# A change to a kernel

A Trainium2 kernel in raw Bass. Each change is traced through the code before it is run; then its result is given, and at the end why.

## The inputs

The reference program's inputs, by name, type and shape:

~~~text
x: float32 [1024, 512]
src: int32 [32768]
dst: int32 [32768]
L0_gnn_weight: float32 [512, 512]
L0_gnn_bias: float32 [512]
L0_ffn_Wg: float32 [512, 8]
L0_ffn_bg: float32 [8]
L0_ffn_W1: float32 [8, 512, 256]
L0_ffn_b1: float32 [8, 256]
L0_ffn_W2: float32 [8, 256, 512]
L0_ffn_b2: float32 [8, 512]
L0_ffn_Ws1: float32 [512, 256]
L0_ffn_bs1: float32 [256]
L0_ffn_Ws2: float32 [256, 512]
L0_ffn_bs2: float32 [512]
L1_gnn_weight: float32 [8, 512, 512]
L1_gnn_bias: float32 [512]
L1_ffn_weight: float32 [512, 512]
~~~

## The kernel

This version passes the check below. Parts that the changes do not touch are left out, as marked.

~~~python
from contextlib import ExitStack
import concourse.bass as bass
from concourse import mybir
F32 = mybir.dt.float32
F32R = mybir.dt.float32r
BF16 = mybir.dt.bfloat16
I32 = mybir.dt.int32
U32 = mybir.dt.uint32
ALU = mybir.AluOpType
ACT = mybir.ActivationFunctionType
AX_X = mybir.AxisListType.X
ABSMAX = bass.bass_isa.ReduceOp.absmax
MAX = bass.bass_isa.ReduceOp.max
P = 128
N = 1024
D = 512
NB = N // P
KD = D // P
# ... lines 19 to 22 left out
NW = N // WD
SH = P // WD
SL = N // SH
# ... lines 26 to 28 left out
DPT = N // TILES
# ... lines 30 to 40 left out
HALVES = N // 512
# ... lines 42 to 45 left out
TOP = 2
CHUNKS = TOP * NB
BLKS = (TOP * N + NR * (P - 1)) // P
# ... lines 49 to 51 left out
XS, YS = 5, 3
# ... lines 53 to 56 left out
EARLY = NB // 2
# ... lines 58 to 74 left out
def build(nc, x_in, src_in, dst_in, w0_in, bias0_in, wg_in, bg_in, w1_in, b1_in, bs1_in, w2_in, b2_in,
          wc_in, bias1_in, wf_in, out):
    ctx = ExitStack()
    with ctx:
        base = (nc.sbuf_base + 31) // 32 * 32
        def at(name, shape, dt, offset):
            return nc.alloc_sbuf_tensor_at(name, shape, dt, offset=base + int(offset * KB))
        def sem(name):
            return ctx.enter_context(nc.semaphore(name))
        AT = at("AT", [P, NB, N], F32R, 0)
        xT_hi = at("xT_hi", [P, KD, N], F32R, 32)
        xT_lo = at("xT_lo", [P, KD, N], F32R, 48)
        x = at("x", [P, NB, D], F32, 64)
        U = 80
        xh = at("xh", [P, 2, D], F32, 200)
# ... lines 90 to 97 left out
        chosen = at("chosen", [P, CHUNKS + 1, NR], BF16, 205.5625)
# ... lines 99 to 119 left out
        number_i = at("number_i", [P, 2], I32, 206.21875)
        number_mod = at("number_mod", [P, 1], F32, 206.40625)
        spare_row = at("spare_row", [P, BLKS], F32, 207.75)
        pair = at("pair", [P, 5, NB], F32, 207.5)
        expert = at("expert", [BR, BLKS + 1], F32, 207.65625)
        iota8 = at("iota8", [P, 8], F32, 206.90625)
        A = at("A", [P, NB, N], F32, U + 0)
        S = at("S", [P, NB, N], F32R, U + 64)
        B = at("B", [P, NB, N], BF16, U + 32)
        y = at("y", [P, NB, D], F32, U + 48)
        y_hi = at("y_hi", [P, NB, D], F32R, U + 0)
        y_lo = at("y_lo", [P, NB, D], F32R, U + 16)
        w0_raw = at("w0_raw", [P, KD, D], F32, U + 96)
        w0_hi = at("w0_hi", [P, KD, D], F32R, U + 104)
        w0_lo = at("w0_lo", [P, KD, D], F32R, U + 112)
# ... lines 135 to 152 left out
        bias0 = at("bias0", [P, D], F32, U + 94)
# ... lines 154 to 175 left out
        ws2_raw = at("ws2_raw", [P, FB, D], F32, U + 116)
        h_raw = at("h_raw", [P, FB, N], F32, U + 104)
        ws1_hi = at("ws1_hi", [P, KD, F], F32R, U + 56)
        ws1_lo = at("ws1_lo", [P, KD, F], F32R, U + 60)
        h_hi = at("h_hi", [P, FB, N], F32R, U + 96)
        h_lo = at("h_lo", [P, FB, N], F32R, U + 104)
        xrows = at("xrows", [P, XROWS, D], F32, U + 48)
        b12_raw = at("b12_raw", [BR, F + D], F32, U + 32)
        b12 = at("b12", [BR, F + D], F32R, 200)
        to_row = at("to_row", [P, BLKS], U32, 203)
        from_row = at("from_row", [P, BLKS], U32, 203.125)
        spread = at("spread", [P, P, 2], BF16, 203.25)
        places = at("places", [1, BLKS], I32, 203.75)
        picks = at("picks", [BR, BLKS + 1], F32R, 203.875)
        xb_hi = at("xb_hi", [P, 2, D], F32R, 32)
        xb_lo = at("xb_lo", [P, 2, D], F32R, 36)
        hb = at("hb", [P, 2, F], F32, 40)
        hb_hi = at("hb_hi", [P, 2, F], F32R, 42)
        hb_lo = at("hb_lo", [P, 2, F], F32R, 44)
        xs = at("xs", [P, XS, D], F32, 46)
# ... lines 196 to 202 stand in the diff
        ids = at("ids", [P, CHUNKS, 2, BLKS], BF16, T + 5)
        gate = at("gate", [P, NB, 8], F32, T + 7)
        top8 = at("top8", [P, NB, 8], F32, T + 7.25)
        top8i = at("top8i", [P, NB, 8], U32, T + 7.5)
        topi = at("topi", [P, TOP, NB], F32, T + 7.75)
        pos = at("pos", [P, CHUNKS, NR], F32, T + 8)
        own_pos = at("own_pos", [P, CHUNKS, NR], F32, T + 8.5)
        cnt_i = at("cnt_i", [P, 2, NR], I32, T + 9)
        slot = at("slot", [P, CHUNKS], F32, T + 9.125)
        slot_i = at("slot_i", [P, 3, CHUNKS], I32, T + 9.25)
        slot_b = at("slot_b", [P, 2, CHUNKS], BF16, T + 9.5)
        idf = at("idf", [P, 2, BLKS], F32, T + 9.75)
        begun = at("begun", [BR, BLKS, NR], F32, T + 10)
        begun_n = at("begun_n", [BR, BLKS], F32, T + 11)
        moved = at("moved", [1, BLKS], F32, T + 11.25)
        wc_hi = [at(f"wc_hi{i}", [P, KD, D], F32R, U + (0, 96)[i]) for i in range(2)]
        wc_lo = [at(f"wc_lo{i}", [P, KD, D], F32R, U + (8, 104)[i]) for i in range(2)]
        wc_raw = at("wc_raw", [P, KD, D], F32, U + 112)
        wc_raw0 = at("wc_raw0", [P, KD, D], F32, U + 8)
        bs = [at(f"b{i}", [P, NB, D], F32, U + 32 - 16 * i) for i in range(2)]
        c_hi = [at("c_hi0", [P, NB, D], F32R, U + 48), at("c_hi1", [P, NB, D], F32R, 64)]
        c_lo = [at("c_lo0", [P, NB, D], F32R, U + 64), at("c_lo1", [P, NB, D], F32R, U + 80)]
        xr = at("xr", [P, NB, D], F32, 64)
        bias1 = at("bias1", [P, D], F32, U + 80)
        deg_row = at("deg_row", [1, N], F32, U + 92)
        xhT = at("xhT", [P, KD, N], F32, U + 32)
        xq = at("xq", [P, KD, N], BF16, U + 84)
        wq = at("wq", [P, KD, D], BF16, U + 0)
        qtmp_w = [[at(f"qtmp_w{c}{n}", [P, 1, D], F32, U + 4 + 6 * c + 2 * n) for n in range(3)] for c in range(2)]
        qtmp_x = [[at(f"qtmp_x{c}{n}", [P, KD, 2 * P], F32, U + (4, 48)[c] + 4 * n) for n in range(3)] for c in range(2)]
        scaled_out = at("scaled_out", [P, ADDED_BY_DMA, D], F32, U + 60)
        amax_wide = at("amax_wide", [P, P], F32, U + 68)
        bank = [ctx.enter_context(nc.psum_tensor(f"bank{i}", [P, 512], F32)) for i in range(8)]
        x_spill = nc.dram_tensor("x_spill", [P, NB, D], F32, kind="Internal").ap()
        at_dram = nc.dram_tensor("at_dram", [P, NB, N], F32, kind="Internal").ap()
        x_dram = nc.dram_tensor("x_dram", [N, D], F32, kind="Internal").ap()
        y_dram = nc.dram_tensor("y_dram", [TOP * N + BLKS * P, D], F32, kind="Internal").ap()
        edges_in = sem("edges_in")
        x_ld = [sem(f"x_ld{m}") for m in range(NB)]
# ... lines 242 to 289 left out
        onehots_ready = sem("onehots_ready")
        ids_done = sem("ids_done")
# ... lines 292 to 307 left out
        h_done = sem("h_done")
        relu_done = sem("relu_done")
        hhi_done = sem("hhi_done")
        hlo_done = sem("hlo_done")
        gathered = [sem(f"gathered{i}") for i in range(XS)]
# ... lines 313 to 323 left out
        shared_done = sem("shared_done")
# ... lines 325 to 335 left out
        wc_ld = sem("wc_ld")
        wchi_done = sem("wchi_done")
# ... lines 338 to 341 left out
        b_done = sem("b_done")
# ... lines 343 to 376 left out
        def _(sp):
            sp.dma_start(dst_i[:, :], dst_in).then_inc(edges_in, 16)
            sp.dma_start(src_i[:, :], src_in).then_inc(edges_in, 16)
            for m in range(NB):
                sp.dma_start(x[:, m, :], x_in[m * P:(m + 1) * P, :]).then_inc(x_ld[m], 16)
# ... lines 382 to 410 left out
            def store_rows(m):
                sp.wait_ge(ln_norm, NB + m + 1)
                sp.dma_start(x_dram[m * P:(m + 1) * P, :], normed(1, m)).then_inc(rows_stored, 16)
# ... lines 414 to 423 left out
            sp.wait_ge(exp_hi_done, 4)
            load_expert(5)
            load_expert(7)
            def load_cheb(s):
                sp.wait_ge(wchi_done, s)
                sp.wait_ge(wclo_done, s)
                src = wc_in[s] if isinstance(s, int) else wc_in[bass.ds(s, 1), :, :].rearrange("e a b -> (e a) b")
                sp.dma_start(wc_raw[:, :, :], src.rearrange("(k p) n -> p k n", p=P)).then_inc(wc_ld, 16)
            for i in range(AT_RING):
                sp.wait_ge(at_stored[i], 16 * 2 * NB // AT_RING)
            for part in range(2):
                sp.wait_ge(yb_done, (NB, 2 * NB + 1)[part])
                for k in range(part * NB // 2, (part + 1) * NB // 2):
                    sp.dma_start(AT[:, k, :].bitcast(F32), at_dram[:, k, :]).then_inc(at_back, 16)
            sp.wait_ge(yb_done, 2 * NB + 2)
            sp.dma_start(wc_raw0[:, :, :], wc_in[0].rearrange("(k p) n -> p k n", p=P)).then_inc(wc_ld, 16)
# ... lines 440 to 452 stand in the diff
            sp.wait_ge(wclo_done, KC)
            sp.dma_start(wc_raw[:, :, :], wf_in.rearrange("(k p) n -> p k n", p=P)).then_inc(wc_ld, 16)
            sp.wait_ge(spilled, 16 * NB)
            sp.wait_ge(prop_done, (KC - 2) * NB)
            sp.dma_start(xr[:, :, :], x_spill).then_inc(x_back, 16)
            sp.dma_start(bias1[:, :], bias1_in.partition_broadcast(P)).then_inc(bias1_ld, 16)
            for m in range(ADDED_BY_DMA):
                sp.wait_ge(b_done, NB * (KC - 1) + m + 1)
                sp.dma_start(out[m * P:(m + 1) * P, :], bs[1][:, m, :]).then_inc(residual_stored, 16)
            for m in range(ADDED_BY_DMA, NB):
                sp.wait_ge(out_ready, m - ADDED_BY_DMA + 1)
                sp.dma_start(out[m * P:(m + 1) * P, :], bs[1][:, m, :]).then_inc(stored, 16)
            sp.wait_ge(residual_stored, 16 * ADDED_BY_DMA)
            sp.wait_ge(out_added, 16 * ADDED_BY_DMA)
            sp.wait_ge(stored, 16 * (NB - ADDED_BY_DMA))
        @block.gpsimd
        def _(pool):
# ... lines 470 to 499 left out
            iota(spare_row[:, :], [[P, BLKS]], TOP * N + 1, 1, consts)
            iota(number_i[:, 0:1], [[0, 1]], 0, 1, consts)
# ... lines 502 to 516 left out
            def ln_rows(i, m):
                pool.wait_ge(ln_var, NB * i + m + 1)
                link(nc.gpsimd.tensor_scalar(veps[:, i, m:m + 1], meanvar[:, i, m, 1:2], EPS, None, ALU.add))
                link(nc.gpsimd.tensor_tensor(rstd[:, i, m:m + 1], veps[:, i, m:m + 1], nhalf[:, 0:1], ALU.pow))
                nc.gpsimd.tensor_scalar(shift[:, i, m:m + 1], meanvar[:, i, m, 0:1], rstd[:, i, m:m + 1], -1.0,
                                        ALU.mult, ALU.mult).then_inc(ln_rstd, 1)
            def split_lo(out_lo, raw, hi, done):
                nc.gpsimd.tensor_tensor(out_lo, raw, hi.bitcast(F32), ALU.subtract).then_inc(done, 1)
            def x_biased(m):
                pool.wait_ge(ln_norm, m + 1)
                nc.gpsimd.tensor_tensor(x[:, m, :], x[:, m, :], bias0[:, :], ALU.add).then_inc(xb_ready, 1)
# ... lines 528 to 535 left out
            for m in range(NB):
                pool.wait_ge(s_rows, m + 1)
                d = S[:, m, m * P:(m + 1) * P]
                link(nc.gpsimd.tensor_scalar(degs[:, DEG0, m:m + 1], degs[:, ROWSUM, m:m + 1], 1.0, None, ALU.add))
                nc.gpsimd.tensor_tensor(degs[:, DINV0, m:m + 1], degs[:, DEG0, m:m + 1], nhalf[:, 0:1], ALU.pow).then_inc(dinv0_ready, 1)
                nc.gpsimd.tensor_tensor(d, d.bitcast(F32), ident[:, :], ALU.add).then_inc(s_ready, 1)
                if 2 <= m < 5:
                    x_biased(m + 3)
            pool.wait_ge(s_rows, NB)
            nc.gpsimd.memset(b12_raw[:, :], 0.0).then_inc(b12_zero, 1)
            for m in range(NB):
                ln_rows(1, m)
            def gather(b):
                if b >= XS:
                    pool.wait_ge(xb_turned, b - XS + 1)
                nc.gpsimd.indirect_dma_start(xs[:, b % XS, :], None, x_dram, bass.IndirectOffsetOnAxis(from_row[:, b:b + 1], 0))\
                    .then_inc(gathered[b % XS], 16)
            def scatter(b):
# ... lines 554 to 560 stand in the diff
            for b in range(XS - 1):
                gather(b)
            pool.wait_ge(gathered[XS - 1], 16)
            gather(XS - 1)
            for b in range(BLKS + BEHIND):
                if b + XS < BLKS:
                    gather(b + XS)
                if b >= BEHIND:
                    scatter(b - BEHIND)
                if 2 * NB + 3 <= b - BEHIND:
                    c = b - BEHIND - (2 * NB + 3)
                    nc.gpsimd.memset(bs[1][:, 2 * c:2 * c + 2, :], 0.0).then_inc(b_zero, 1)
            def cheb_lo(s, i):
                pool.wait_ge(wchi_done, s + 1)
                split_lo(wc_lo[i][:, :, :], wc_raw[:, :, :], wc_hi[i][:, :, :], wclo_done)
            for m in range(NB):
                ln_rows(2, m)
# ... lines 578 to 580 left out
            with pool.Fori(0, 3) as t:
                for i in range(2):
                    cheb_lo(2 * t + i + 2, i)
            pool.wait_ge(x_back, 16)
            pool.wait_ge(bias1_ld, 16)
            def xr_biased(m):
                nc.gpsimd.tensor_tensor(xr[:, m, :], xr[:, m, :], bias1[:, :], ALU.add).then_inc(xr_ready, 1)
# ... lines 588 to 596 left out
            for m in range(ADDED_BY_DMA):
                pool.wait_ge(fp8_scaled, m + 1)
                nc.gpsimd.dma_start(out[m * P:(m + 1) * P, :], scaled_out[:, m, :], accum_op=ALU.add).then_inc(out_added, 16)
        @block.scalar
        def _(act):
            def copy(out_ap, in_ap, done, scale=1.0):
                nc.scalar.activation(out_ap, in_ap, ACT.Copy, scale=scale).then_inc(done, 1)
# ... lines 604 to 614 left out
            def turn_hi(i, m):
                act.wait_ge(ln_turned, NB * i + m + 1)
                copy(xT_hi[:, :, m * P:(m + 1) * P],
                     bank[turn_bank(i, m)][:, :].rearrange("p (k n) -> p k n", k=KD), ln_hi)
            act.wait_ge(w0_ld, 16)
            copy(w0_hi[:, :, :], w0_raw[:, :, :], w0_split)
            def counted(g):
                act.wait_ge(win_done, g + 1)
                counts = bank[g % 3][:, :].rearrange("p (d h) -> p h d", h=SH)
                dsts = slice(g * 512 // SH, (g + 1) * 512 // SH)
                nc.scalar.activation(B[:, :, dsts], counts, ACT.Sign).then_inc(win_kept, 1)
                copy(A[:, :, dsts], counts, win_kept)
            def placed(k, banks):
                for q in range(2):
# ... lines 629 to 632 left out
                    nc.scalar.activation(at_stage[:, n % AT_RING, :], bank[banks[q]][:, :], ACT.Copy,
# ... lines 634 to 637 left out
            for kt in range(NB):
# ... lines 639 to 644 left out
                turn_hi(0, kt)
# ... lines 646 to 668 left out
            def hidden(j):
                act.wait_ge(h_done, j + 1)
                f, cols = j % FB, slice(j // FB * 512, j // FB * 512 + 512)
                nc.scalar.activation(h_raw[:, f, cols], bank[GCN_BANKS[j]][:, :], ACT.Relu, bias=bs1T[:, f:f + 1]).then_inc(relu_done, 1)
                act.wait_ge(relu_done, j + 1)
# ... lines 674 to 676 left out
            for m in range(NB + 1):
                if m == XROWS:
                    act.wait_ge(rows_stored, 16 * XROWS)
                if m < NB:
                    normalise(1, m, x[:, m, :])
                if 6 <= m < NB:
                    hidden(m - 6)
                if m:
                    turn_hi(1, m - 1)
                if m == 1:
                    shared_hi(ws2_hi[:, :, :], ws2_raw[:, :, :], 2)
                    shared_hi(ws1_hi[:, :, :], ws1_raw[:, :, :], 2)
                if m == 3:
                    act.wait_ge(b12_ld, 64)
                    copy(b12[:, :], b12_raw[:, :], b12_hi_done)
            expert_hi(2)
            hidden(2)
            hidden(3)
# ... lines 695 to 700 stand in the diff
                    act.wait_ge(xw_done, NB * (s - 1))
                copy(wc_hi[i][:, :, :], (wc_raw0 if isinstance(s, int) and s == 0 else wc_raw)[:, :, :], wchi_done)
            def block_hi(b):
                act.wait_ge(xb_turned, b + 1)
                copy(xb_hi[:, b % 2, :], bank[6 + b % 2][:, :], xb_hi_done)
            block_hi(0)
            block_hi(1)
            for b in range(BLKS):
                act.wait_ge(hb_done, b + 1)
                nc.scalar.activation(hb[:, b % 2, :], bank[(0, 3)[b % 2]][:, 0:F], ACT.Relu).then_inc(hb_kept, 1)
                if b + 2 < BLKS:
                    block_hi(b + 2)
                act.wait_ge(hb_turned, b + 1)
                copy(hb_hi[:, b % 2, :], bank[4 + b % 2][:, 0:F], hb_hi_done)
                if b + 4 < NR:
                    if b == 0:
                        act.wait_ge(b12_ready, 1)
                    expert_hi(b + 4)
                if b == 2 * NB + 4:
                    cheb_hi(0, 0)
            def scaled_hi(s, m, i):
                act.wait_ge(b_done, NB * s + m + 1)
                copy(c_hi[i][:, m, :], bs[i][:, m, :], chi_done, scale=degs[:, DINV1, m:m + 1])
            act.wait_ge(shared_done, NB)
            for half in range(HALVES):
# ... lines 726 to 734 stand in the diff
                    copy(bs[0][:, m - 4, :], bank[m % 4][:, :], b_done)
# ... lines 736 to 743 stand in the diff
                    s = 2 * t + 1 + j
                    for m in range(NB):
                        scaled_hi(s, m, 1 - j)
                        if m == 0:
                            cheb_hi(s + 1, j)
            def scaled_x(c):
                act.wait_ge(xscale_ready, 1)
                act.wait_ge(xT_kept, XQ_FROM[c + 1])
                part = xhT[:, :, XQ_FROM[c] * P:XQ_FROM[c + 1] * P]
                copy(part, part, x_scaled, scale=x_scale)
            for m in range(NB + 1):
                if m < NB:
                    act.wait_ge(b_done, NB * (KC - 1) + m + 1)
                    if m == NB - 1:
                        act.wait_ge(last_range, 1)
                        act.wait_ge(ln_rstd, NB * 3 + m + 1)
# ... lines 760 to 768 left out
                if m == 0:
                    act.wait_ge(wscale_ready, 1)
                    for k in range(KD):
                        copy(wc_raw[:, k, :], wc_raw[:, k, :], w_scaled, scale=w_scale)
# ... lines 773 to 779 left out
        def _(dve):
# ... lines 781 to 790 left out
            def turn_lo(i, m):
                dve.wait_ge(ln_hi, NB * i + m + 1)
                cols = slice(m * P, (m + 1) * P)
# ... lines 794 to 801 left out
            nc.vector.scalar_tensor_tensor(joint[:, :], dst_i[:, :], float(SH), shi_i[:, :], ALU.mult, ALU.add).then_inc(idx_rows, 1)
            nc.vector.tensor_copy(slo[:, :], slo_i[:, :]).then_inc(idx_rows, 1)
            dve.wait_ge(consts, 1)
            link(nc.vector.scalar_tensor_tensor(tilemm[:, :, :], tilemm_i[:, :, :], 1.0, tileno[:, :, :],
                                                ALU.mult, ALU.subtract))
# ... lines 807 to 809 left out
            link(nc.vector.tensor_scalar(off[:, 3:4], off[:, 1:2], -1.0, -float(BELOW), ALU.mult, ALU.add))
# ... lines 811 to 830 left out
            def first_stats(kt):
                dve.wait_ge(x_ld[kt], 16)
# ... lines 833 to 853 left out
            def general_path():
# ... lines 855 to 860 left out
                for c in range(2):
                    nc.vector.tensor_scalar(diag[:, c, :], ident[:, :], pairmm[:, c:c + 1], None, ALU.mult).then_inc(diag_ready, 1)
                dve.wait_ge(index_rows, 1)
                link(nc.vector.tensor_scalar(wmask[:, 0, :], bank[3][0:NW, 0:PAIRS], wstart[:, 1:2], None, ALU.is_lt))
                link(nc.vector.scalar_tensor_tensor(wmask[:, 1, :], bank[3][0:NW, PAIRS:2 * PAIRS], wstart[:, 0:1],
                                                    wmask[:, 0, :], ALU.is_ge, ALU.mult))
                nc.vector.scalar_tensor_tensor(wsel[:, 0, :], wmask[:, 1, :], -float(PAIRS), iotap[:, 0, :], ALU.mult, ALU.add)
                link(nc.vector.tensor_tensor(wsel[:, 1, :], wmask[:, 1, :], iotap[:, 1, :], ALU.mult))
# ... lines 869 to 878 left out
                for kt in range(NB):
                    for w in range(2 * WG * kt, 2 * WG * (kt + 1)):
# ... lines 881 to 883 left out
                        with dve.Fori(first, after) as v:
                            dve.wait_ge(oh_used, v + 1)
                            slot = v & (RING - 1)
                            for h in range(2):
                                tile = (v + shift) * 2 + h
                                nc.vector.tensor_scalar(oh_row[:, bass.ds(slot, 1), h, :], iotab[:, :].rearrange("p (a n) -> p a n", a=1),
                                                        wbase[:, w:w + 1], jT[:, bass.ds(tile, 1)], ALU.add, ALU.is_equal)
                                last = nc.vector.tensor_scalar(oh_col[:, bass.ds(slot, 1), h, :], iotab[:, :].rearrange("p (a n) -> p a n", a=1),
                                                               sF[:, bass.ds(tile, 1)], None, ALU.is_equal)
# ... lines 893 to 909 left out
            for m in range(NB + 1):
# ... lines 911 to 913 left out
                if m < NB:
# ... lines 915 to 917 left out
                    nc.vector.scalar_tensor_tensor(S[:, m, :], B[:, m, :], 1.0, bank[BT_BANKS[m % 4]][:, :].bitcast(BF16), ALU.mult, ALU.max,
# ... lines 919 to 921 left out
                if m:
                    dve.wait_ge(y_hi_ready, m)
                    nc.vector.scalar_tensor_tensor(y_lo[:, m - 1, :], y[:, m - 1, :], degs[:, DINV0, m - 1:m], y_hi[:, m - 1, :].bitcast(F32),
                                                   ALU.mult, ALU.subtract).then_inc(y_lo_ready, 1)
            def expert_lo(e, k):
                dve.wait_ge(exp_hi_done, e + 1)
                part = slice(k * KD * F, (k + 1) * KD * F)
# ... lines 929 to 935 left out
            def shared_lo(j):
                dve.wait_ge(hhi_done, j + 1)
                f, cols = j % FB, slice(j // FB * 512, j // FB * 512 + 512)
                nc.vector.tensor_tensor(h_lo[:, f, cols], h_raw[:, f, cols], h_hi[:, f, cols].bitcast(F32), ALU.subtract).then_inc(hlo_done, 1)
            def shared_out(m):
                dve.wait_ge(shared_done, m + 1)
                nc.vector.scalar_tensor_tensor(x[:, m, :], bank[SHARED_BANKS[m % EARLY]][:, :], 0.5, x[:, m, :],
                                               ALU.mult, ALU.add).then_inc(x_summed, 1)
# ... lines 944 to 947 left out
            def gates(first, after):
                dve.wait_ge(gates_done, after)
                logits = bank[gate_bank(first)][:, 0:16 * NB].rearrange("p (m c) -> p m c", m=NB)
                rows = slice(first, after)
                link(nc.vector.tensor_tensor(gate[:, rows, :], logits[:, rows, 0:8], tall(bgb[:, :], after - first), ALU.add))
                link(nc.vector.tensor_tensor(gate[:, rows, :], logits[:, rows, 8:16], gate[:, rows, :], ALU.add))
# ... lines 954 to 959 left out
            for m in range(NB + 2):
                if m < NB:
                    dve.wait_ge(gcn_done, m + 1)
                    nc.vector.scalar_tensor_tensor(x[:, m, :], bank[GCN_BANKS[m % 4]][:, :], degs[:, DINV0, m:m + 1], x[:, m, :],
                                                   ALU.mult, ALU.add).then_inc(gcn_kept, 1)
# ... lines 965 to 975 left out
                if m == 5:
                    link(nc.vector.tensor_scalar(number_i[:, 1:2], number_i[:, 0:1], LOW - 1, None, ALU.bitwise_and))
                    link(nc.vector.tensor_copy(number_mod[:, :], number_i[:, 1:2]))
# ... lines 979 to 990 left out
            link(nc.vector.tensor_copy(topi[:, :, :], top8i[:, :, 0:TOP].rearrange("p m c -> p c m")))
            experts = topi[:, :, :].rearrange("p c m -> p (c m)")
            nc.vector.tensor_tensor(chosen[:, 0:CHUNKS, :], wide(experts, NR), tall(iota8[:, :], CHUNKS), ALU.is_equal).then_inc(chosen_ready, 1)
            nc.vector.tensor_tensor(pair[:, 0, :], top8[:, :, 1], top8[:, :, 0], ALU.subtract).then_inc(topdiff, 1)
            dve.wait_ge(ranked, 1)
            link(nc.vector.tensor_scalar(cnt_i[:, 0, :], bank[1][:, CHUNKS * NR:(CHUNKS + 1) * NR], float(P - 1), None, ALU.add))
            link(nc.vector.tensor_scalar(cnt_i[:, 1, :], cnt_i[:, 0, :], P.bit_length() - 1, None, ALU.logical_shift_right))
            link(nc.vector.tensor_scalar(starts[:, 0, NR:], cnt_i[:, 1, :], 1.0, None, ALU.max))
            for n in range(3):
                link(nc.vector.tensor_tensor(starts[:, n + 1, NR:], starts[:, n, NR:], starts[:, n, NR - 2 ** n:2 * NR - 2 ** n], ALU.add))
            first_blk = starts[:, 3, NR - 1:2 * NR - 1]
            ranks = bank[1][:, 0:CHUNKS * NR].rearrange("p (j e) -> p j e", e=NR)
            link(nc.vector.scalar_tensor_tensor(pos[:, :, :], tall(first_blk, CHUNKS), float(P), ranks, ALU.mult, ALU.add))
            link(nc.vector.tensor_tensor(own_pos[:, :, :], pos[:, :, :], chosen[:, 0:CHUNKS, :], ALU.mult))
            link(nc.vector.tensor_reduce(slot[:, :], own_pos[:, :, :], AX_X, ALU.add))
# ... lines 1006 to 1009 left out
            link(nc.vector.tensor_tensor(in_blk[:, :, :], wide(slot_b[:, 1, :], BLKS), tall(spread[:, 0:BLKS, 0], CHUNKS), ALU.is_equal))
            nc.vector.tensor_scalar(ids[:, :, 0, :], in_blk[:, :, :], number[:, 0:1], None, ALU.mult)
            nc.vector.tensor_tensor(ids[:, :, 1, :], in_blk[:, :, :], wide(spread[:, 0:CHUNKS, 0], BLKS), ALU.mult)
            pairs = [P, CHUNKS // 2, P, 2]
            nc.vector.tensor_tensor(oh_slot[:, :, :, :], slot_b[:, 0, :].rearrange("p (t o h) -> p t o h", o=1, h=2).broadcast_to(pairs),
                                    spread[:, :, :].rearrange("p (o n) h -> p o n h", o=1).broadcast_to(pairs), ALU.is_equal).then_inc(onehots_ready, 1)
            nc.vector.tensor_tensor(begun[:, :, :], wide(spread[0:BR, 0:BLKS, 0], NR), tall(first_blk[0:BR, :], BLKS), ALU.is_ge)
            dve.wait_ge(ids_done, 1)
            link(nc.vector.tensor_copy(idf[:, 1, :], bank[2][:, 0:BLKS]))
            link(nc.vector.scalar_tensor_tensor(idf[:, 0, :], bank[2][:, BLKS:2 * BLKS], float(P), idf[:, 1, :], ALU.mult, ALU.add))
            link(nc.vector.scalar_tensor_tensor(idf[:, 1, :], idf[:, 0, :], 0.5, spare_row[:, :], ALU.is_lt, ALU.mult))
            link(nc.vector.scalar_tensor_tensor(to_row[:, :], idf[:, 0, :], 1.0, idf[:, 1, :], ALU.subtract, ALU.add))
            nc.vector.tensor_scalar(from_row[:, :], to_row[:, :], N - 1, None, ALU.bitwise_and).then_inc(ids_ready, 1)
            shared_out(0)
            link(nc.vector.tensor_reduce(begun_n[:, :], begun[:, :, :], AX_X, ALU.add))
            link(nc.vector.tensor_scalar(expert[:, 0:BLKS], begun_n[:, :], 1.0, None, ALU.subtract))
            nc.vector.tensor_scalar(picks[:, 0:BLKS], expert[:, 0:BLKS], number_mod[0:BR, 0:1], None, ALU.is_equal)
            link(nc.vector.tensor_scalar(moved[:, :], expert[0:1, 0:BLKS], float(PARKED), 3.0, ALU.is_ge, ALU.mult))
            nc.vector.tensor_tensor(places[:, :], expert[0:1, 0:BLKS], moved[:, :], ALU.add).then_inc(places_ready, 1)
# ... lines 1029 to 1031 left out
            shared_out(1)
            shared_out(2)
            expert_lo(1, 0)
            shared_out(3)
# ... lines 1036 to 1043 left out
            def cheb_lo(s, k):
                dve.wait_ge(wchi_done, s + 1)
                ks = slice(k * KD // 2, (k + 1) * KD // 2)
                raw = wc_raw if s else wc_raw0
                op = nc.vector.tensor_tensor(wc_lo[s][:, ks, :], raw[:, ks, :], wc_hi[s][:, ks, :].bitcast(F32), ALU.subtract)
                if k == 1:
                    op.then_inc(wclo_done, 1)
# ... lines 1051 to 1055 left out
            for b in range(BLKS):
# ... lines 1057 to 1062 left out
                if b + 3 < NR:
                    for k in range(2):
                        expert_lo(b + 3, k)
                if b == NR:
                    dve.wait_ge(topexp, 1)
                    link(nc.vector.tensor_scalar(pair[:, 2, :], pair[:, 1, :], 1.0, None, ALU.add))
                    link(nc.vector.reciprocal(pair[:, 3, :], pair[:, 2, :]))
                    link(nc.vector.tensor_tensor(pair[:, 4, :], pair[:, 1, :], pair[:, 3, :], ALU.mult))
                if NR < b <= NR + 2:
                    shared_lo(b - NR + 1)
                if b >= BLKS - 2:
                    cheb_lo(0, b - BLKS + 2)
            block_out(BLKS - 1)
            def scaled_lo(s, m, i):
                dve.wait_ge(chi_done, NB * s + m + 1)
                nc.vector.scalar_tensor_tensor(c_lo[i][:, m, :], bs[i][:, m, :], degs[:, DINV1, m:m + 1], c_hi[i][:, m, :].bitcast(F32),
# ... lines 1079 to 1094 stand in the diff
                    dve.wait_ge(x_summed, NB + m + 1)
                    ln_stats(2, m, x[:, m, :])
                if 2 <= m < NB + 2:
                    turn_lo(2, m - 2)
                if m == 3:
                    dve.wait_ge(deg1_pow, 1)
                    link(nc.vector.tensor_tensor(degs[:, DINV1, :], degs[:, DINV1, :], degs[:, DEG_POS, :], ALU.mult))
# ... lines 1102 to 1113 stand in the diff
            def propagate(s, m, i, factor, banks=4):
                dve.wait_ge(prop_done, NB * (s - 1) + m + 1)
                dve.wait_ge(xw_taken, NB * s + m + 1)
                return nc.vector.scalar_tensor_tensor(bs[i][:, m, :], bank[4 + m % banks][:, :], degs[:, factor, m:m + 1], bs[i][:, m, :],
                                                      ALU.mult, ALU.add).then_inc(b_done, 1)
            def cheb_step(s, i):
                take_xw(s, 0, i)
                take_xw(s, 1, i)
                for m in range(NB):
                    propagate(s, m, i, M2_DINV1)
                    if m + 2 < NB:
                        take_xw(s, m + 2, i)
                    if m:
                        scaled_lo(s, m - 1, i)
                scaled_lo(s, NB - 1, i)
            dve.wait_ge(b_zero, 4)
# ... lines 1130 to 1132 left out
            def round_pair(pair_no, stages, outs, values, tmp, done, ready, ready_count):
                for stage_no in stages:
                    for c in range(2):
# ... lines 1136 to 1143 left out
                        if stage_no == 1:
                            op = nc.vector.tensor_scalar(mags[:, :, :], exps[:, :, :], 2.0 ** -6, MAGIC, ALU.max, ALU.mult)
                        if stage_no == 2:
                            op = nc.vector.scalar_tensor_tensor(sums[:, :, :], v, -FP8_MAX, mags[:, :, :], ALU.max, ALU.add)
# ... lines 1148 to 1151 left out
            def scale_of(amax_all, scale, guarded):
                link(nc.vector.tensor_scalar(guarded, amax_all, 1e-12, None, ALU.max))
                link(nc.vector.reciprocal(scale, guarded))
                return nc.vector.tensor_scalar(scale, scale, FP8_MAX, None, ALU.mult)
            def round_weights(n, stages):
                ks = [slice(2 * n + c, 2 * n + c + 1) for c in range(2)]
                if n and stages[0] == 0:
                    dve.wait_ge(wq_ready, 2)
                round_pair(n, stages, [wq[:, k, :] for k in ks], [wc_raw[:, k, :] for k in ks], qtmp_w, wq_ready, w_scaled, 2 * n + 1)
# ... lines 1161 to 1165 left out
            def x_part(c):
                first, after = XQ_FROM[c] * P, XQ_FROM[c + 1] * P
                return slice(first, after), [t[:, :, 0:after - first] for t in qtmp_x[c % 2]]
# ... lines 1169 to 1175 left out
            def x_magics(c):
# ... lines 1177 to 1180 left out
                nc.vector.tensor_scalar(mags, exps, 2.0 ** -6, MAGIC, ALU.max, ALU.mult).then_inc(x_step, 1)
            def x_plus(c):
                cols, (_, mags, sums) = x_part(c)
                dve.wait_ge(x_step, x_steps[1, c])
                nc.vector.scalar_tensor_tensor(sums, xhT[:, :, cols], -FP8_MAX, mags, ALU.max, ALU.add).then_inc(x_step, 1)
# ... lines 1186 to 1191 left out
            def add_x(m):
                dve.wait_ge(xw_taken, NB * S7 + m + 1)
                dve.wait_ge(xr_ready, m + 1)
                nc.vector.tensor_tensor(bs[1][:, m, :], bs[1][:, m, :], xr[:, m, :], ALU.add).then_inc(x_added, 1)
# ... lines 1196 to 1199 left out
            dve.wait_ge(wc_ld, 16 * (KC + 1))
            nc.vector.tensor_reduce(w_amax, wc_raw[:, :, :].rearrange("p k n -> p (k n)"), AX_X, ALU.max,
                                    apply_absolute_value=True).then_inc(wamax, 1)
            for m in range(NB + 1):
                if m < NB:
                    dve.wait_ge(x_added, m + 1)
                    propagate(S7, m, 1, NEG_DINV1, banks=2)
                    dve.wait_ge(b_done, NB * S7 + m + 1)
# ... lines 1208 to 1214 left out
                if m == NB - 1:
                    dve.wait_ge(b_done, NB * S7 + NB)
# ... lines 1217 to 1235 left out
            nc.vector.tensor_scalar(x_scale, x_scale, FP8_MAX, None, ALU.mult).then_inc(xscale_ready, 1)
            dve.wait_ge(xscale_ready, 1)
            link(nc.vector.reciprocal(x_unscale, x_scale))
            nc.vector.tensor_tensor(out_scale, x_unscale, w_unscale, ALU.mult).then_inc(xscale_ready, 1)
# ... lines 1240 to 1250 left out
            for m in range(ADDED_BY_DMA, NB):
                dve.wait_ge(fp8_done, m + 1)
                nc.vector.scalar_tensor_tensor(bs[1][:, m, :], bank[m][:, :], out_scale, bs[1][:, m, :],
                                               ALU.mult, ALU.add).then_inc(out_ready, 1)
        @block.tensor
        def _(pe):
            def mm(out_ap, lhsT, rhs, start, stop):
                return nc.tensor.matmul(out_ap, lhsT, rhs, start=start, stop=stop)
            def product(out_ap, terms, first=0, after=None):
                for n in range(first, len(terms) if after is None else after):
                    a, c = terms[n]
                    last = mm(out_ap, a, c, n == 0, n == len(terms) - 1)
# ... lines 1263 to 1270 left out
            def x_times(w_hi_ap, w_lo_ap, m):
                rows = slice(m * P, (m + 1) * P)
# ... lines 1273 to 1319 left out
            def clear(g):
                if g >= 3:
                    pe.wait_ge(win_kept, 2 * (g - 2))
                mm(bank[g % 3][:, :], zerob[:, :], jconst[:, 0:P, :].rearrange("p (o n) h -> p o (n h)", o=1).broadcast_to([P, 2, 2 * P]),
                   True, False)
            def sorted_path():
                clear(0)
                for kt in range(NB):
                    for g in (2 * kt, 2 * kt + 1):
                        pe.wait_ge(oh_ready, g + 1)
                        for n in range(TG):
# ... lines 1331 to 1333 left out
                            for w in (g - 1, g, g + 1):
                                lo, hi = max(start, 512 * w), min(start + RC, 512 * w + 512)
                                if 0 <= w < NG and lo < hi:
                                    final = w == g - 1 and n == 2 or w == g == NG - 1 and n == TG - 1
                                    last = mm(bank[w % 3][:, lo - 512 * w:hi - 512 * w], oh_cols[g % 3][:, n // 2, :, n % 2],
# ... lines 1339 to 1342 left out
            def general_path():
                pe.wait_ge(slow_consts, 7)
                pe.wait_ge(diag_ready, 2)
                mm(bank[3][0:NW, 0:2 * PAIRS], ones_w[:, :], diag[:, :, :], True, True).then_inc(index_rows, 1)
                pe.wait_ge(wcol_ready, 1)
                mm(bank[3][0:1, 0:NW + 1], wcol[:, 3:4], tri[:, :], True, True)
                mm(bank[3][0:1, P:P + NW], wcol[:, 2:3], ident[0:NW, 0:NW], True, True).then_inc(index_rows, 1)
                pe.wait_ge(tab_ready, 2)
                for kt in range(NB):
                    for g in (2 * kt, 2 * kt + 1):
                        if g >= 3:
                            pe.wait_ge(win_kept, 2 * (g - 2))
                        for q in range(WG):
                            w = g * WG + q
                            sums = bank[g % 3][:, q * SL:(q + 1) * SL]
                            mm(sums, zerob[:, :], iotab[:, :], True, False)
                            first = pe.value_load(tab[0:1, w:w + 1], min_val=0, max_val=NW * PAIRS)
                            after = pe.value_load(tab[0:1, w + 1:w + 2], min_val=1, max_val=NW * PAIRS)
                            with pe.Fori(first, after) as v:
                                pe.wait_ge(oh_ready, v + 1)
                                slot = v & (RING - 1)
                                for h in range(2):
                                    last = mm(sums, oh_col[:, bass.ds(slot, 1), h, :], oh_row[:, bass.ds(slot, 1), h, :], False, False)
                                last.then_inc(oh_used, 1)
                            last = mm(sums, zerob[:, :], iotab[:, :], False, True)
# ... lines 1368 to 1376 left out
            def gcn_terms(k, m):
                rows, sums = slice(m * P, (m + 1) * P), bank[GCN_BANKS[m % 4]][:, :]
                mm(sums, S[:, k, rows], y_hi[:, k, :], k == 0, False)
                return mm(sums, S[:, k, rows], y_lo[:, k, :], False, k == NB - 1)
# ... lines 1381 to 1403 left out
            def hidden_part(j, first=0, after=None):
                f, half = j % FB, j // FB
                cols, fs = slice(half * 512, half * 512 + 512), slice(f * P, (f + 1) * P)
                t = []
                for k in range(KD):
                    t.append((ws1_hi[:, k, fs], xT_hi[:, k, cols]))
                    t.append((ws1_hi[:, k, fs], xT_lo[:, k, cols]))
                    t.append((ws1_lo[:, k, fs], xT_hi[:, k, cols]))
                pe.wait_ge(ws_lo_done, 1)
                pe.wait_ge(gcn_kept, j + 5)
                pe.wait_ge(ln_lo, NB + 4 * half + 4)
                last = product(bank[GCN_BANKS[j]][:, :], t, first, after)
                if after is None:
                    last.then_inc(h_done, 1)
            def gate_logits(m):
                pe.wait_ge(ln_lo, NB + m + 1)
                rows = slice(m * P, (m + 1) * P)
                for k in range(KD):
                    mm(bank[gate_bank(m)][:, 16 * m:16 * m + 16], xT_hi[:, k, rows], wg_hilo[:, k, :], k == 0, False)
                    last = mm(bank[gate_bank(m)][:, 16 * m:16 * m + 8], xT_lo[:, k, rows], wg_hilo[:, k, 0:8], False, k == KD - 1)
                last.then_inc(gates_done, 1)
            pe.wait_ge(wg_split, 1)
            gate_logits(0)
            gate_logits(1)
            turn(1, 4)
            gate_logits(2)
            gate_logits(3)
            hidden_part(0)
            turn(1, 5)
            gate_logits(4)
            hidden_part(1)
            turn(1, 6)
            gate_logits(5)
            turn(1, 7)
            gate_logits(6)
# ... lines 1439 to 1445 stand in the diff
            mm(bank[1][:, 0:every], earlier[:, :], flat, True, False)
# ... lines 1447 to 1454 stand in the diff
                t = []
                for f in range(FB):
                    t.append((h_hi[:, f, rows], ws2_hi[:, f, :]))
                    t.append((h_hi[:, f, rows], ws2_lo[:, f, :]))
                    t.append((h_lo[:, f, rows], ws2_hi[:, f, :]))
                t.append((picks[:, BLKS:BLKS + 1].broadcast_to([BR, P]), b12[:, F:]))
# ... lines 1461 to 1474 stand in the diff
                if b >= 2:
                    pe.wait_ge(xb_lo_done, b - 1)
                for k in range(KD):
                    last = nc.tensor.transpose(bank[6 + b % 2][:, k * P:(k + 1) * P], xs[:, b % XS, k * P:(k + 1) * P], ident[:, :])
                last.then_inc(xb_turned, 1)
            def weights(where, layer, part, n):
                width = (F, D)[layer]
                first = part * 2 * KD * F + layer * KD * F + n * width
                return W[:, bass.ds(where, 1), first:first + width]
            def block_hidden(b, where):
                pe.wait_ge(xb_lo_done, b + 1)
                pe.wait_ge(exp_lo_done, min(b, NR - 1) + 1)
                if b >= 2:
                    pe.wait_ge(hb_kept, b - 1)
                t = []
                for k in range(KD):
# ... lines 1491 to 1522 left out
            pe.wait_ge(x_summed, EARLY)
# ... lines 1524 to 1533 left out
            def xw(s, m, i):
                if m == 0:
                    pe.wait_ge(wchi_done, s + 1)
                    pe.wait_ge(wclo_done, s + 1)
                if isinstance(s, int) and s == 0:
# ... lines 1539 to 1542 left out
                    else:
                        pe.wait_ge(b_done, m - 3)
                else:
                    pe.wait_ge(xw_taken, NB * s + m - 3)
                product(bank[m % 4][:, :], x_times(wc_hi[i], wc_lo[i], m)).then_inc(xw_done, 1)
            def prop(s, m, i, cast, banks):
                pe.wait_ge(clo_done, NB * s)
                if m >= banks:
                    pe.wait_ge(b_done, NB * s + m - banks + 1)
                rows = slice(m * P, (m + 1) * P)
                t = [(cast(AT[:, k, rows]), cast(part[:, k, :])) for k in range(NB) for part in (c_hi[i], c_lo[i])]
                product(bank[4 + m % banks][:, :], t).then_inc(prop_done, 1)
            def cheb(cast):
                pe.wait_ge(hb_lo_done, BLKS)
                pe.wait_ge(hb_kept, BLKS)
                for m in range(EARLY, NB):
                    shared_out(m)
# ... lines 1560 to 1604 left out
def kernel(x, src, dst, L0_gnn_weight, L0_gnn_bias, L0_ffn_Wg, L0_ffn_bg, L0_ffn_W1, L0_ffn_b1,
# ... lines 1606 to 1611 left out
    arrays = {
# ... lines 1613 to 1621 left out
        "bs1_in": rows(L0_ffn_bs1).reshape(FB, P).T,
# ... lines 1623 to 1631 left out
    out = nc.dram_tensor("out", [N, D], F32, kind="ExternalOutput").ap()
# ... lines 1633 to 1635 left out
~~~

## The check

Each version is built for the chip and then run in the instruction-level simulator with its race detector on. The run must end, and the outputs must be finite and agree with the reference within bounds. A version can fail by a data race, a semaphore race, a deadlock, NaN or inf, wrong values, a read of memory that it has not written, or a refusal by the build. The simulator fills memory that was never written with NaN and refuses most reads of bytes that still belong to an earlier tile. The race detector takes semaphore waits and drains, with what follows from them, as order. Queue order serves between TensorE's matmuls and transposes, except in the row-tile case below; on another engine it does not order a compute instruction's write after an earlier compute instruction's read, whatever the distance. It also counts as data races, when nothing orders them, two engines on one PSUM bank and 32-partition quadrant, reads included; two matmuls from different row tiles of one tiling mode into one bank and quadrant; and two Pool instructions in which different Q7 cores both read or both write the same 16 partitions, the cores being counted from each operand's start partition. A wait on an engine's compute instruction covers its earlier compute instructions. Most reads of SBUF or PSUM bytes last written under another tensor's name are refused, padding included.

## Change 1, to the kernel above

~~~diff
--- before.py
+++ after.py
@@ -196,7 +196,7 @@
         yb = at("yb", [P, YS, D], F32, 56)
         ws2_hi = at("ws2_hi", [P, FB, D], F32R, U + 112)
         ws2_lo = at("ws2_lo", [P, FB, D], F32R, U + 116)
-        mixed = [at(f"mixed{c}", [P, NB, D], F32, U + 48 + 16 * c) for c in range(TOP)]
+        mixed = at("mixed", [P, TOP, NB, D], F32, U + 48)
         T = U + 80
         oh_slot = at("oh_slot", [P, CHUNKS // 2, P, 2], BF16, T)
         in_blk = at("in_blk", [P, CHUNKS, BLKS], BF16, T + 4)
@@ -440,13 +440,12 @@
             for i in range(YS):
                 sp.wait_ge(scattered[i], 16 * ((BLKS - i + YS - 1) // YS))
             for m in range(NB):
-                for c in range(TOP):
-                    sp.dma_start(mixed[c][:, m, :], y_dram[c * N + m * P:c * N + (m + 1) * P, :]).then_inc(x_ld[m], 16)
-            sp.wait_ge(shared_done, NB)
-            load_cheb(1)
+                sp.dma_start(mixed[:, :, m, :], y_dram[0:TOP * N, :].rearrange("(c n) d -> n c d", c=TOP)[m * P:(m + 1) * P, :, :]).then_inc(x_ld[m], 16)
             for m in range(NB):
                 sp.wait_ge(x_summed, NB + m + 1)
                 sp.dma_start(x_spill[:, m, :], x[:, m, :]).then_inc(spilled, 16)
+                if m == 1:
+                    load_cheb(1)
             with sp.Fori(2, KC) as s:
                 load_cheb(s)
             sp.wait_ge(wchi_done, KC)
@@ -554,7 +553,7 @@
                 pool.wait_ge(yb_kept, b + 1)
                 nc.gpsimd.indirect_dma_start(y_dram, bass.IndirectOffsetOnAxis(to_row[:, b:b + 1], 0), yb[:, b % YS, :], None).then_inc(scattered[b % YS], 16)
             pool.wait_ge(rows_stored, 16 * NB)
-            pool.wait_ge(h_done, 4)
+            pool.wait_ge(h_done, 2)
             nc.gpsimd.indirect_dma_start(xs[:, XS - 1, :], None, x_dram, bass.IndirectOffsetOnAxis(number_i[:, 0:1], 0))\
                 .then_inc(gathered[XS - 1], 16)
             pool.wait_ge(ids_ready, 1)
@@ -695,6 +694,12 @@
             act.wait_ge(topdiff, 1)
             nc.scalar.activation(pair[:, 1, :], pair[:, 0, :], ACT.Exp).then_inc(topexp, 1)
             expert_hi(3)
+            def cheb_hi_part(k):
+                act.wait_ge(wc_ld, 32)
+                ks = slice(k * KD // 2, (k + 1) * KD // 2)
+                op = nc.scalar.activation(wc_hi[1][:, ks, :], wc_raw[:, ks, :], ACT.Copy)
+                if k == 1:
+                    op.then_inc(wchi_done, 1)
             def cheb_hi(s, i):
                 act.wait_ge(wc_ld, 16 * (s + 1))
                 if not isinstance(s, int) or s >= 2:
@@ -726,9 +731,11 @@
                 act.wait_ge(deg_rows, half + 1)
                 copy(deg_row[:, half * 512:half * 512 + 512], bank[DEG_BANKS[half]][0:1, :], deg_rows_kept)
             for m in range(NB + 4):
+                if m == 1:
+                    turn_hi(2, 0)
                 if m < NB:
                     normalise(2, m, x[:, m, :])
-                if 1 <= m <= NB:
+                if 2 <= m <= NB:
                     turn_hi(2, m - 1)
                 if m >= 4:
                     act.wait_ge(xw_done, m - 3)
@@ -736,8 +743,8 @@
                     if m == 4:
                         act.wait_ge(dinv1_ready, 1)
                     scaled_hi(0, m - 4, 0)
-                if m == 4:
-                    cheb_hi(1, 1)
+                if m in (5, 6):
+                    cheb_hi_part(m - 5)
             act.wait_ge(spilled, 16 * NB)
             with act.Fori(0, 3) as t:
                 for j in range(2):
@@ -1079,16 +1086,16 @@
                                                ALU.mult, ALU.subtract).then_inc(clo_done, 1)
             for m in range(EARLY, NB):
                 shared_out(m)
-            for m in range(NB + 5):
+            for m in range(NB + 7):
                 if m == 2:
                     dve.wait_ge(deg1_done, 1)
                     nc.vector.tensor_scalar(degs[:, DEG_POS, :], bank[4][:, 0:NB], 0.0, None, ALU.is_gt)
                     nc.vector.tensor_scalar(degs[:, DEG1, :], bank[4][:, 0:NB], 1e-30, None, ALU.max).then_inc(deg1_kept, 1)
                 if m < NB:
-                    dve.wait_ge(x_ld[m], 16 * (1 + TOP))
+                    dve.wait_ge(x_ld[m], 32)
                     dve.wait_ge(x_summed, m + 1)
                     for c in range(TOP):
-                        last = nc.vector.scalar_tensor_tensor(x[:, m, :], mixed[c][:, m, :], pair[:, 3 + c, m:m + 1], x[:, m, :], ALU.mult, ALU.add)
+                        last = nc.vector.scalar_tensor_tensor(x[:, m, :], mixed[:, c, m, :], pair[:, 3 + c, m:m + 1], x[:, m, :], ALU.mult, ALU.add)
                         if c == 0:
                             link(last)
                     last.then_inc(x_summed, 1)
@@ -1102,12 +1109,12 @@
                     nc.vector.tensor_scalar(degs[:, M2_DINV1, :], degs[:, DINV1, :], -2.0, None, ALU.mult)
                     nc.vector.tensor_scalar(degs[:, NEG_DINV1, :], degs[:, DINV1, :], -1.0, None, ALU.mult).then_inc(dinv1_ready, 1)
                     dve.wait_ge(dinv1_ready, 1)
-                if m >= 5:
-                    dve.wait_ge(b_done, m - 4)
+                if m >= 7:
+                    dve.wait_ge(b_done, m - 6)
                     nc.vector.engine_nop().then_inc(xw_taken, 1)
-                    scaled_lo(0, m - 5, 0)
-                if m in (NB - 2, NB - 1):
-                    cheb_lo(1, m - NB + 2)
+                    scaled_lo(0, m - 7, 0)
+                if m in (NB, NB + 1):
+                    cheb_lo(1, m - NB)
             def take_xw(s, m, i):
                 dve.wait_ge(xw_done, NB * s + m + 1)
                 nc.vector.tensor_tensor(bs[i][:, m, :], bank[m % 4][:, :], bs[i][:, m, :], ALU.subtract).then_inc(xw_taken, 1)
@@ -1439,7 +1446,7 @@
             gate_logits(7)
             pe.wait_ge(degmax_ready, 1)
             nc.tensor.transpose(bank[6][0:1, 0:P], mult_max, ident[:, :]).then_inc(big_all, 1)
-            hidden_part(2, 0, KD)
+            hidden_part(2, 0, 6)
             pe.wait_ge(chosen_ready, 1)
             flat = chosen[:, :, :].rearrange("p j e -> p (j e)")
             every = (CHUNKS + 1) * NR
@@ -1447,8 +1454,13 @@
             for n in range(1, CHUNKS + 1):
                 last = mm(bank[1][:, n * NR:every], onesb[:, 0:1].broadcast_to([P, P]), flat[:, 0:every - n * NR], False, n == CHUNKS)
             last.then_inc(ranked, 1)
-            hidden_part(2, KD)
+            hidden_part(2, 6)
             hidden_part(3)
+            pe.wait_ge(relu_done, 3)
+            pe.wait_ge(onehots_ready, 1)
+            for j in range(CHUNKS):
+                last = mm(bank[2][:, 0:2 * BLKS], oh_slot[:, j // 2, :, j % 2], ids[:, j, :, :].rearrange("p c n -> p (c n)"), j == 0, j == CHUNKS - 1)
+            last.then_inc(ids_done, 1)
             def shared_out(m):
                 pe.wait_ge(hlo_done, 2 + m // EARLY * 2)
                 rows = slice(m * P, (m + 1) * P)
@@ -1461,14 +1473,8 @@
                 product(bank[SHARED_BANKS[m % EARLY]][:, :], t).then_inc(shared_done, 1)
             pe.wait_ge(ws_lo_done, 2)
             pe.wait_ge(b12_ready, 2)
-            pe.wait_ge(relu_done, 3)
-            shared_out(0)
-            pe.wait_ge(onehots_ready, 1)
-            for j in range(CHUNKS):
-                last = mm(bank[2][:, 0:2 * BLKS], oh_slot[:, j // 2, :, j % 2], ids[:, j, :, :].rearrange("p c n -> p (c n)"), j == 0, j == CHUNKS - 1)
-            last.then_inc(ids_done, 1)
             pe.wait_ge(relu_done, 4)
-            for m in range(1, EARLY):
+            for m in range(EARLY):
                 shared_out(m)
             def block_turn(b):
                 pe.wait_ge(gathered[b % XS], 16 * (b // XS + (2 if b % XS == XS - 1 else 1)))
~~~

### Trace

1. Hunks in order.
- `mixed` becomes one tensor `[P, TOP, NB, D]` at U+48 (32 KiB).
- SP issues one DMA per m for both halves, on `x_ld[m]`. `load_cheb(1)` loses `shared_done` and moves after the m = 1 spill.
- Pool's first gather into `xs[:, XS - 1, :]` waits `h_done` 2 instead of 4.
- ACT gets `cheb_hi_part` (`wc_hi[1]`, `wchi_done`).
- ACT runs `turn_hi(2, 0)` before `normalise(2, 1)`, and the parts run at m = 5, 6.
- DVE's loop grows to NB + 7. It waits `x_ld` 32, delays `scaled_lo` by two trips and runs `cheb_lo(1, .)` at m = 8, 9.
- PE cuts `hidden_part(2)` at term 6.
- PE's `ids` matmuls into `bank[2]` move before `shared_out(0)`.

2. `mixed`: a row is D·4 = 2 KiB, so c = 1 starts 16 KiB on, at U+64 as before. The DMA destination `mixed[:, :, m, :]` is (128, 2, 512) with partitions in dim 0. The source "n c d" sliced to 128 rows has the same shape. The count is 16 from the first load of x plus 16, and `dve.wait_ge(x_ld[m], 32)` is the exact total.

3. Does `load_cheb(1)` overwrite `ws2_hi` and `ws2_lo` (U+112 to U+120) while PE still reads them? It follows `sp.wait_ge(x_summed, NB + m + 1)` at m = 1, a value of 10. The first eight increments come from DVE's `shared_out`, each after `dve.wait_ge(shared_done, m + 1)`. All eight PE products are therefore finished, and the removed wait is implied.

4. `wc_hi[1]` (U+96) overlaps `h_hi`, and `wc_lo[1]` (U+104) overlaps `h_lo`. ACT holds `act.wait_ge(shared_done, NB)` before its loop. DVE's `cheb_lo(1, .)` waits `wchi_done` 2, which comes from the second part. The first part has no increment, but a wait on the later ACT instruction covers it.

5. Can the new order deadlock? ACT at m = 5 waits `wc_ld` 32, so it needs SP past `x_summed` 10, given by DVE's trip 1. DVE's trip 8 needs `wchi_done` 2 from ACT's trip 6, which needs `xw_done` 3 and row statistics from DVE's trip 6 or earlier. DVE's trip 7 waits `b_done` 1 from ACT's trip 4. The last trip, m = 14, waits `b_done` 8 from ACT's trip 11 and raises `xw_taken` to 8. `turn_hi(2, 0)` needs only row 0 normalised, then runs once, and m from 2 to 8 gives rows 1 to 7. No cycle shows in the printed lines; the PE order around 1560 to 1604 is left out.

6. `c_hi[0]` and `c_lo[0]` lie over `mixed`. ACT writes row m - 4 at trip m, after statistics that depend on DVE having summed that row of `mixed`. DVE writes `c_lo` row m - 7 still later. The delay only widens this distance.

7. PE's `ids` matmuls keep `relu_done` 3 and `onehots_ready` 1 in front. DVE waits `ids_done` before its own `shared_out(0)`, and `onehots_ready` precedes that wait, so the swap makes no loop. `shared_out(0)` now also follows `relu_done` 4, which ACT gives by `hidden(3)`. The values of `SHARED_BANKS` are left out.

8. Pool's gather: who still uses the bytes of `xs[:, XS - 1, :]` when `h_done` is 2? `xs` starts at 46 and a slot is 2 KiB, so slot 4 is bytes 54 to 56 KiB. `xT_lo` starts at 48; each k plane is N·4 = 4 KiB. Plane k = 1 is 52 to 56, and 54 to 56 is exactly `xT_lo[:, 1, 512:1024]`.

9. FB: `h_hi` at U+96 fills up to `h_lo` at U+104, 8 KiB, so FB = 2, agreeing with four `hidden` calls over two halves. In `hidden_part(j)`, `half = j // FB`: j = 0, 1 read columns 0 to 511, and j = 2, 3 read columns 512 to 1023. `h_done` 2 means j = 0 and 1 are finished. Those two never touch slot 4's bytes.

10. Remaining readers: the term `(ws1_hi[:, k, fs], xT_lo[:, k, cols])` at k = 1 is term 4 of each product. For j = 2 it lies in `hidden_part(2, 0, 6)`, issued after `hidden_part(1)`. For j = 3 it lies in `hidden_part(3)`, after `chosen_ready` and the ranking matmuls. `gate_logits(5)` to `gate_logits(7)` also follow `hidden_part(1)` and read `xT_lo` columns 640 to 1023 in every k.

11. Could another wait order the gather after them? Pool's other wait is `rows_stored` 16·NB. `store_rows(m)` waits `ln_norm` NB + m + 1, which says ACT normalised the rows, not that PE read their transposes. Before it stand `ln_rows(1, m)` waits on `ln_var`, also upstream. `ids_ready` comes after the gather. The old `h_done` 4 was the wait that covered `hidden_part(3)` and everything earlier on PE.

12. Writers are open too. `turn_lo(1, m)` for the last rows fills `xT_lo` columns up to 1023 and signals `ln_lo`. `hidden_part(1)` waits only `ln_lo` NB + 4, and no wait on Pool reaches `ln_lo` NB + 8. The SWDGE gather thus races PE reads in columns 512 to 1023, and possibly the DVE write of the last rows. The Trainium skill's overview says engines run in parallel and synchronise only through semaphores.

13. Weighing: the other hunks close on printed waits. The lowered `h_done` leaves a DMA write of 54 to 56 KiB unordered with `hidden_part(3)`'s read on every schedule. Should the gather land early, the read would meet bytes last written as `xs`, and a chip could give bad hidden values, but that depends on timing. The missing order does not. Forecast: the race detector reports a data race between the first gather and the PE reads of `xT_lo`.

Verdict before the run: it fails with a data race (chance of passing: 5 in 100).

### Result

The version failed with a data race.

~~~text
RaceCondition: Single-core race (core 0)
WRITE(xs_161) without proper synchronization with prior op READ(xT_lo_51) which is PE instruction #847, but this WRITE is only synchronized with PE instructions through #839. The current op is SDMA packets on SWDGE queue 0 (qPoolDynamic) engines 0,1,2,3,4,5,6,7,8,9,10,11,12,13,14,15 (#0 on engine 0).
Prior Instruction I-12757 :  PE Matmult out=[dt.float32@bank1_set+80:[[512, 128], [1, 8]]] in=[dt.float32r@wg_hilo_67_set+16:[[64, 128], [1, 8]], dt.float32r@xT_lo_51_set+1664:[[4096, 128], [1, 128]]] start_tensor_calc=False stop_tensor_calc=False tile_size=(128, 128) tile_position=(0, 0) 
Current Instruction I-614 :  PL DMACopy out=[dt.float32@xs_161_set+2048:[[2560, 128], [1, 512]]] in=[dt.float32@x_dram_set:[[512, 1024], [1, 512]], dt.int32@number_i_75_set:[[2, 128], [1, 1]], R[Pool_last_index_612]] queue=qPoolDynamic mode=Copy oob_is_err=True cce_op=AluOpType.bypass single_packet=False ant_dge_precooked=False  update:S[gathered4]+=16
~~~

## Trying a fix

Steps 8 to 11 hold. The prior read, `xT_lo`+1664 = 1024 + 640 into `bank1`+80, is k = 1 of `gate_logits(5)`, PE #847. Pool's `h_done` 2 orders the gather only through #839, the end of `hidden_part(1)`. Only 4 also covers `hidden_part(3)`, the last reader.

~~~diff
--- before.py
+++ after.py
@@ -554,5 +554,5 @@
                 nc.gpsimd.indirect_dma_start(y_dram, bass.IndirectOffsetOnAxis(to_row[:, b:b + 1], 0), yb[:, b % YS, :], None).then_inc(scattered[b % YS], 16)
             pool.wait_ge(rows_stored, 16 * NB)
-            pool.wait_ge(h_done, 2)
+            pool.wait_ge(h_done, 4)
             nc.gpsimd.indirect_dma_start(xs[:, XS - 1, :], None, x_dram, bass.IndirectOffsetOnAxis(number_i[:, 0:1], 0))\
                 .then_inc(gathered[XS - 1], 16)
~~~

With `h_done` 4 the gather follows `hidden_part(3)`, and with it all gate reads and, through `ln_lo`, the last `turn_lo` writes. PE reaches that product without needing a gather, even with the moved `ids` matmuls, so no new wait cycle arises. No byte or count changes. The remaining risk is a second fault hidden behind the first, in the longer DVE loop, the split weight copies or left-out bank values; the printed waits close there. Chance of passing: 88 in 100.

The patched version passed the check.

The pass confirms the cause: a wait for `hidden_part(3)` orders the gather, and the patch cures the fault; the patched version was not run on a chip. It gives up the gather's earlier start. Slot 3, 52 to 54 KiB, holds only columns 0 to 511, whose readers `h_done` 2 covers; a gather there, finished before `gather(3)`, is untried. That #839 ends `hidden_part(1)` rests on the left-out `turn`. No other hunk was tested alone.

## Why change 1 failed

The deciding rule is in the check and in the Trainium skill's architecture overview: engines run in parallel, and unsynchronised access to one memory is a real hazard. In the passing kernel `pool.wait_ge(h_done, 4)` protected these bytes, since a wait on `hidden_part(3)` also covers the `gate_logits` reads and `hidden_part(2)` before it on PE. A chip can read overwritten values; not run there.

The trace in hindsight. The forecast was right. Step 8 placed slot 4, step 10 listed `gate_logits(5)`, the very reader in the message, and step 11 showed that `rows_stored` does not cover it.

Step 12's open writers narrow: `gate_logits(4)`, issued before `hidden_part(1)`, waits `ln_lo` NB + 5, so at most rows 5 to 7 of `turn_lo` remain open. No message names that second pair. The patched version closes it too, because `hidden_part(3)` waits `ln_lo` NB + 8. Step 13's bad values stay not run. Step 5 leans on left-out PE lines and step 7 on left-out `SHARED_BANKS`; the pass of the patched version, which keeps those hunks, settles both for the simulator.

To carry over. When a wait's count is lowered ahead of a DMA into a buffer that shares bytes with an operand, list every reader and writer of those bytes that the old count covered and the new count does not, and look for another order for each. Include unrelated matmuls that the old count covered merely because they stand earlier in the same queue.
